# A change to a kernel

A Trainium2 kernel in raw Bass. Each change is traced through the code before it is run; then its result is given, and at the end why.

## The inputs

The reference program's inputs, by name, type and shape:

~~~text
x: float32 [4, 512, 512]
ctx_2048: float32 [4, 512, 512]
g_xattn: float32 [2]
g_ffn: float32 [2]
L0_xattn_Wi: float32 [1536, 16]
L0_xattn_bi: float32 [16]
L0_xattn_Wf: float32 [1536, 16]
L0_xattn_bf: float32 [16]
L0_xattn_ln_scale: float32 [512]
L0_ffn_gate_cp: float32 [8134]
L0_ffn_up_cp: float32 [8134]
L0_ffn_down_cp: float32 [8134]
L1_ffn_gate_w: float32 [2048, 512]
L1_ffn_up_w: float32 [2048, 512]
L1_ffn_down_w: float32 [512, 2048]
~~~

## The kernel

This version passes the check below. Parts that the changes do not touch are left out, as marked.

~~~python
from contextlib import ExitStack
import concourse.bass as bass
from concourse import mybir
import numpy as np
F32 = mybir.dt.float32
F16 = mybir.dt.float16
BF16 = mybir.dt.bfloat16
U32 = mybir.dt.uint32
U8 = mybir.dt.uint8
I32 = mybir.dt.int32
ALU = mybir.AluOpType
ACT = mybir.ActivationFunctionType
# ... lines 13 to 15 left out
P = 128
B, S, D = 4, 512, 512
NC = S // P
KD = D // P
TILES = B * NC
# ... lines 21 to 23 left out
INTER = 2048
KI = INTER // P
def scoped(nc, used):
    def sem(name):
        used.append(nc.alloc_semaphore(name))
        return used[-1]
# ... lines 30 to 32 left out
        self.eng, self.sem, self.it, self.per, self.n = eng, sem, it, per, 0
# ... lines 34 to 65 left out
    sem = scoped(nc, used)
# ... lines 67 to 84 left out
    ST = sb("ST", [P, NC, 6])
    MV = sb("MV", [P, B, NC, 2])
    SD = sb("SD", [P, B, NC])
    RS = sb("RS", [P, NC])
# ... lines 89 to 93 left out
    EPS = sb("EPS", [P, 3])
    T = [ps("T0")]
# ... lines 96 to 110 left out
    consts_in, tanh_ready, eps_ready = sem("a_consts_in"), sem("a_tanh"), sem("a_eps")
# ... lines 112 to 269 left out
            def spread(b):
                act.wait_ge(vr_ready, 2 * b + 2)
                nc.scalar.activation(VR[:, :], VR[:, :], ACT.Sqrt, scale=1.0 / DH, bias=EPS[:, 2:3]).then_inc(sv_ready, 1)
# ... lines 273 to 313 left out
            def transposes(b, first):
                for n in range(8 * b + first, 8 * b + first + 4):
                    src = xn_room[b % 2] if first == 0 else ctx_room[b]
                    if first:
                        pe.wait_ge(ctx_in[b], 16)
                    if n >= 6:
                        pe.wait_ge(t_taken, n - 5)
                    for c in range(NC):
                        if n % 8 == 0:
                            pe.wait_ge(xn_ready, b * NC + c + 1)
                        last = pe.transpose(ring[n % 6][:, c * P:(c + 1) * P], src[:, c, (n % 4) * P:(n % 4 + 1) * P], idf)
                    last.then_inc(t_ready, 1)
# ... lines 326 to 652 left out
RUNS = N_FLAT // P
RC = RUNS // P
SUB = 512
POLY = 4
# ... lines 657 to 664 left out
CLASSES = 8
PIECES = 5
# ... lines 667 to 671 left out
NF = N_RAW + MOMS
ROWS_C = INTER // CLASSES
def row_classes():
# ... lines 675 to 680 left out
    for c in range(CLASSES):
        rows = np.sort(by_knot[c * ROWS_C:(c + 1) * ROWS_C])
# ... lines 683 to 696 left out
CT_HIGH, CT_LOW, CT_AGAIN, CT_ROWS = 0, 32, 64, 64 + PIECES * POLY
def stacked(select):
    high = select.astype(np.float16)
    low = (select - high.astype(np.float64)).astype(np.float16)
    out = np.zeros((CT_ROWS, select.shape[1]), np.float16)
    for at, part in ((CT_HIGH, high), (CT_LOW, high), (CT_AGAIN, low)):
        out[at:at + PIECES * POLY] = part
    return out
def class_constants():
# ... lines 706 to 709 left out
    moments = np.zeros((D, CLASSES, 32))
    for c, (rows, knots, centre, regions, raw) in enumerate(row_classes()):
        at = slice(c * ROWS_C, (c + 1) * ROWS_C)
        phase = t[rows * D] - i[rows * D]
        for p in range(PIECES):
# ... lines 715 to 720 left out
            high = value[3].astype(np.float16).astype(np.float64)
# ... lines 722 to 732 left out
    moments = moments.reshape(KD, P, CLASSES * 32).transpose(1, 0, 2)
    index = ROW_ORDER.reshape(INTER // P, P).T
# ... lines 735 to 739 left out
def class_windows(cps):
    _, i = spline_grid()
    base = i.reshape(INTER, D)[ROW_ORDER, 0]
    at = np.clip(base[:, None] - 1 + np.arange(2 * POLY)[None, :], 0, N_CTRL - 1)
# ... lines 744 to 752 left out
def spline_constants():
    t, i = spline_grid()
    first = np.arange(RUNS) * P
# ... lines 756 to 769 left out
def windows(cp):
    _, i = spline_grid()
    base = i[np.arange(RUNS) * P][down_order()]
    at = np.clip(base[None, :] - 1 + np.arange(5)[:, None], 0, N_CTRL - 1)
    return np.ascontiguousarray(np.asarray(cp)[at].reshape(5, P, RC).transpose(1, 0, 2))
class SplineCoefficients:
    def __init__(self, nc, A, SCL, CO, scratch, stack):
        def sb(name, shape, dt=F32):
            return stack.enter_context(nc.sbuf_tensor(name, shape, dt))
        self.A, self.SCL, self.CO, self.scratch = A, SCL, CO, scratch
# ... lines 780 to 789 left out
        self.loaded, self.mx_ready, self.all_max, self.parts_ready, self.parts_stored, self.own = (
            nc.alloc_semaphore("k_" + n) for n in ("loaded", "mx", "all_max", "parts", "parts_stored", "own"))
    def load(self, sp):
        sp.dma_start(self.WIN[:, :, :], self.A["spline_windows"]).then_inc(self.loaded, 16)
        sp.dma_start(self.COEF[:, :, :, :],
                     self.A["spline_coefs"].rearrange("p (q m f) -> p q m f", q=2, m=4)).then_inc(self.loaded, 16)
        sp.dma_start(self.CPW[:, :, :, :], self.A["class_windows"]).then_inc(self.loaded, 16)
        sp.dma_start(self.CCOEF[:, :, :, :, :], self.A["class_coefs"].rearrange(
            "p (q n m k) -> p q n m k", q=PIECES, n=INTER // P, m=POLY)).then_inc(self.loaded, 16)
    def store(self, sp):
        sp.wait_ge(self.parts_ready, 3)
        for part in range(3):
# ... lines 802 to 807 left out
    def vector_steps(self, v):
        WIN, CPW, COEF, CCOEF, TMP, CF, CO, PB, MX, MXA, SC, SCL = (
# ... lines 810 to 814 left out
        v.wait_ge(self.loaded, 64)
# ... lines 816 to 819 left out
        for piece in range(2):
# ... lines 821 to 842 left out
        for t in range(2):
            step(v.tensor_scalar(CO[:, t, :, :], CO[:, t, :, :], SC[:, t:t + 1], None, ALU.mult))
# ... lines 845 to 849 left out
        step(v.tensor_tensor(CF[:, :, :, :], CF[:, :, :, :], PB[:, 0, :, :, :], ALU.subtract))
        v.tensor_copy(PB[:, 1, :, :, :], CF[:, :, :, :]).then_inc(parts_ready, 1)
        v.wait_ge(parts_ready, 2)
        yield
        step(v.tensor_tensor(CF[:, :, :, :], CF[:, :, :, :], PB[:, 1, :, :, :], ALU.subtract))
        v.tensor_copy(PB[:, 2, :, :, :], CF[:, :, :, :]).then_inc(parts_ready, 1)
CLASS_UNITS = 2 * INTER // SUB
# ... lines 857 to 868 stand in the diff
    sem = nc.alloc_semaphore
    NAT = sb("NAT", [P, KI, 2, D], F16)
    PW = sb("PW", [24, P])
    PWB = sb("PWB", [24, P], BF16)
    SEL = sb("SEL", [CT_ROWS, 2, CLASSES, NF], F16)
    CT = sb("CT", [CT_ROWS, 2, INTER], F16)
    MKC = sb("MKC", [NF, INTER // 4], I32)
    RH = W2[0:24, :, :, :].rearrange("p k a c -> p (k a c)").bitcast(BF16).rearrange("p (q a c) -> p q a c", q=RUNS // QW, a=2)
    MK = sb("MK", [P, RUNS // 4], I32)
    WF = sb("WF", [P, 4, SUB])
    ST = sb("STW", [P, TILES, 6])
    SD = sb("SDW", [P, TILES])
# ... lines 881 to 932 stand in the diff
            for u in range(UNITS_W):
                pool.wait_ge(wh_ready, u + 1)
                pool.tensor_tensor(weights(u, 1), WF[0:rows(u), u % 4, :], weights(u, 0), ALU.subtract).then_inc(wl_ready, 1)
        @block.scalar
        def _(act):
# ... lines 938 to 1073 stand in the diff
BLK = 32
QT = 1024
QTILES = D * INTER // (P * QT)
def rounded(v, own, src, val, mag, inv, nb):
    blocks = lambda a: a.rearrange("p (n k) -> p n k", k=BLK)
    wide = lambda a: a.unsqueeze(2).to_broadcast([P, nb, BLK])
    own.inc(v.tensor_tensor(blocks(val), blocks(src), wide(inv), ALU.mult))
    own.wait()
# ... lines 1082 to 1089 left out
    own.inc(v.tensor_tensor(val, val, mag, ALU.subtract))
# ... lines 1091 to 1105 left out
class WeightPeaks:
    def __init__(self, nc, A, AM, MXA, stack):
        self.raw, self.AM, self.MXA = A["ffn1_weights"], AM, MXA
        self.VAL = stack.enter_context(nc.sbuf_tensor("VALP", [P, 2, QT], F32))
        self.MX = stack.enter_context(nc.sbuf_tensor("MXQ", [P, 3], F32))
        self.raw_loaded = [nc.alloc_semaphore(f"p_raw{i}") for i in range(2)]
        self.peak_ready, self.mx_ready, self.all_max = (nc.alloc_semaphore("p_" + n) for n in ("peak", "mx", "all_max"))
# ... lines 1113 to 1129 left out
STEPS = KI
# ... lines 1131 to 1141 left out
    turned, last = [], -1
    for e in ended:
        last = max(e + 2, last + 1)
# ... lines 1145 to 1150 left out
class WeightQuantiser:
# ... lines 1152 to 1154 left out
    def place(self, nc, A, store, stack):
# ... lines 1156 to 1161 left out
        sem = nc.alloc_semaphore
# ... lines 1163 to 1167 left out
    def load(self, sp, n):
        if n >= Q_SLOTS:
            sp.wait_ge(self.ql_ready, n - Q_SLOTS + 1)
        sp.dma_start(self.VAL[:, n % Q_SLOTS, :], self.raw[n]).then_inc(self.raw_loaded[n % Q_SLOTS], 16)
# ... lines 1172 to 1177 left out
    def scales(self, v):
        n = [0]
        def step(ins):
            n[0] += 1
            ins.then_inc(self.scale_own, 1)
            v.wait_ge(self.scale_own, n[0])
        v.wait_ge(self.all_max, 1)
        step(v.tensor_scalar(self.MXA[:, :], self.MXA[:, :], 1e-30, None, ALU.max))
        step(v.tensor_scalar(self.SCQ[:, :].bitcast(U32), self.MXA[:, :].bitcast(U32), 0x7F800000, None, ALU.bitwise_and))
        step(v.reciprocal(self.SC[:, :], self.SCQ[:, :]))
        step(v.tensor_scalar(self.SC[:, :], self.SC[:, :], 8192.0, None, ALU.mult))
        step(v.tensor_scalar(self.AM[:, :, :], self.AM[:, :, :], 1.0 / 448.0, 1e-30, ALU.mult, ALU.max))
# ... lines 1190 to 1221 left out
    def low(self, pool, n):
        pool.wait_ge(self.qh_ready, n + 1)
        pool.tensor_tensor(self.Q[:, n % 2, 1, :], self.VAL[:, n % Q_SLOTS, :], self.Q[:, n % 2, 0, :],
                           ALU.subtract).then_inc(self.ql_ready, 1)
    def high(self, act, n):
        act.wait_ge(self.val_ready, n + 1)
        if n >= 2:
            act.wait_ge(self.stored[n % 2], 16 * (n // 2))
        self.nc.scalar.copy(self.Q[:, n % 2, 0, :], self.VAL[:, n % Q_SLOTS, :]).then_inc(self.qh_ready, 1)
    def turn(self, pe, n, banks, idh):
        pe.wait_ge(self.ql_ready, n + 1)
        for part in range(2):
            out = banks[part][:, :].bitcast(F16)
            for j in range(QT // P):
                at = j * P if n // QTILES < 2 else (j % KD) * 2 * P + (j // KD) * P
                last = pe.transpose(out[:, j * P:(j + 1) * P], self.Q[:, n % 2, part, at:at + P], idh)
            last.then_inc(self.tw_ready, 1)
    def turned(self, act, n, banks):
        for part in range(2):
            act.wait_ge(self.tw_ready, 2 * n + part + 1)
            self.nc.scalar.copy(self.Q[:, n % 2, part, :], banks[part][:, :].bitcast(F16)).then_inc(self.tw_taken, 1)
# ... lines 1243 to 1245 left out
class Features:
    def __init__(self, nc, A, X, MV, RS, idf, kept, stack):
        def sb(name, shape, dt=F32):
            return stack.enter_context(nc.sbuf_tensor(name, shape, dt))
        self.nc, self.A, self.X, self.MV, self.RS, self.idf, self.kept_at = nc, A, X, MV, RS, idf, kept
        self.XN = sb("XN0", [P, NC, D])
        self.XQ = sb("XQ0", [P, 2, KD, S], F16)
        self.MQ = sb("MQ0", [P, 2, 2, S], F16)
        self.CM = sb("CM0", [P, KD, CLASSES * 32], F16)
        self.F = [sb(f"F0{i}", [P, 2, CLASSES, S], F16) for i in range(2)]
        (self.cm_loaded, self.xq_kept, self.mq_kept, self.xn_ready, self.t_ready, self.xh_ready, self.xl_ready,
         self.m_ready, self.mh_ready, self.ml_ready) = (nc.alloc_semaphore("c_" + n) for n in (
             "cm", "xq_kept", "mq_kept", "xn", "t", "xh", "xl", "m", "mh", "ml"))
        self.f_loaded = [nc.alloc_semaphore(f"c_f{i}") for i in range(2)]
        self.taken = None
    def load(self, sp):
        sp.dma_start(self.CM[:, :, :], self.A["class_moments"].rearrange("p (k f) -> p k f", k=KD)).then_inc(self.cm_loaded, 16)
# ... lines 1263 to 1268 left out
    def keep_elements(self, sp, b):
        sp.wait_ge(self.xl_ready, b * KD + KD)
        sp.dma_start(self.kept_at[b % 2, 0:D].rearrange("(k p) a s -> p a k s", p=P), self.XQ[:, :, :, :]).then_inc(self.xq_kept, 16)
    def near_elements(self, sp, b):
        sp.wait_ge(self.xq_kept, 16 * (b + 1))
        for r in range(WINDOWS - 1):
            self.elements(sp, b, r)
    def keep_moments(self, sp, b):
        sp.wait_ge(self.ml_ready, b * 2 + 2)
        sp.dma_start(self.kept_at[b % 2, D:FEATURE_ROWS].rearrange("(m p) a s -> p m a s", p=P),
                     self.MQ[:, :, :, :]).then_inc(self.mq_kept, 16)
    def near_moments(self, sp, b):
        sp.wait_ge(self.mq_kept, 16 * (b + 1))
        self.elements(sp, b, WINDOWS - 1)
        sp.dma_start(self.F[b % 2][N_RAW:NF, :, :, :], self.kept_at[b % 2, D:FEATURE_ROWS].rearrange(
            "(c f) a s -> f a c s", f=32)[0:MOMS]).then_inc(self.f_loaded[b % 2], 16)
    def in_place(self, pe, b):
        pe.wait_ge(self.f_loaded[b % 2], 16 * (WINDOWS + 1) * (b // 2 + 1))
    def norm(self, v, b, cs):
        for c in cs:
            if b:
                v.wait_ge(self.t_ready, b * KD)
            n = b * NC + c
            v.tensor_scalar(self.XN[:, c, :], self.X[:, n, :], self.MV[:, n, 0:1], self.RS[:, n:n + 1],
                            ALU.subtract, ALU.mult).then_inc(self.xn_ready, 1)
    def high(self, act, b, ks, T):
        for k in ks:
            act.wait_ge(self.t_ready, b * KD + k + 1)
            self.nc.scalar.activation(self.XQ[:, 0, k, :], T[k % 2][:, :], ACT.Copy, scale=XS).then_inc(self.xh_ready, 1)
    def low(self, v, b, ks, T):
        for k in ks:
# ... lines 1300 to 1311 stand in the diff
    def t_free(self, pe):
# ... lines 1313 to 1335 stand in the diff
    sem = nc.alloc_semaphore
    F = features.F
    HL = sb("HL0", [P, KI, S], F16)
    HH = sb("HH0", [P, KI, S], F16)
    SG = sb("SG0", [P, 2, S])
    HM = sb("HM0", [P, 2, S])
    DS = sb("DS0", [P, 4])
    T, GU = ([stack.enter_context(nc.psum_tensor(f"F{n}{i}", [P, 512], F32)) for i in range(2)] for n in ("T", "G"))
    DN = [stack.enter_context(nc.psum_tensor(f"FD{i}", [P, 512], F32)) for i in range(NC)]
    w2_loaded = [sem(f"c_w2{i}") for i in range(2)]
    (g_ready, u_ready, sg_ready, hm_ready, hh_ready, hl_ready, dn_ready, x_added, ds_ready) = (sem("c_" + n) for n in (
        "g", "u", "sg", "hm", "hh", "hl", "dn", "x_added", "ds"))
    def pair(b, i):
        return ((GU, DN[0:2], DN[2:4])[i % 3]) if b == 0 else GU
    def stage_tiles(s):
        return range(sum(STAGE_TILES[0:s]), sum(STAGE_TILES[0:s + 1]))
    with nc.Block() as block:
        @block.sync
        def _(sp):
            sp.wait_ge(nat_stored, 16 * (KI // 4))
# ... lines 1356 to 1375 left out
        def _(pool):
            def step(b, i):
                pool.wait_ge(hh_ready, b * KI + i + 1)
                pool.tensor_tensor(HL[:, KI - 1 - i, :], HM[:, i % 2, :], HH[:, i, :], ALU.subtract).then_inc(hl_ready, 1)
            pool.wait_ge(idx_loaded, 16)
            pool.wait_ge(nat_stored, 16 * (KI // 4))
            for i in range(KI):
                pool.indirect_dma_start(W2[:, i, :, :].rearrange("p a c -> p (a c)"), None, natural,
                                        bass.IndirectOffsetOnAxis(ap=IDX[:, i:i + 1], axis=0)).then_inc(w2_loaded[2 * i // KI], 16)
            for s in range(STAGES):
                for i in range(STEPS):
                    at = s * STEPS + i
# ... lines 1388 to 1396 left out
        def _(act):
            def silu(b, i):
# ... lines 1399 to 1401 left out
                nc.scalar.activation(SG[:, i % 2, :], pair(b, i)[0][:, :], ACT.Silu, scale=DS[:, 0:1]).then_inc(sg_ready, 1)
            def high(b, i):
                act.wait_ge(hm_ready, b * KI + i + 1)
                nc.scalar.copy(HH[:, i, :], HM[:, i % 2, :]).then_inc(hh_ready, 1)
            act.wait_ge(ds_ready, 5)
            for i in range(KI):
                silu(0, i)
                if i:
                    high(0, i - 1)
            high(0, KI - 1)
            for s in range(STAGES):
                for i in range(STEPS):
                    at = s * STEPS + i
                    for n in range(Q_TILES):
                        if TURN_STEP[n] + 1 == at:
                            quantiser.turned(act, n, T)
                    if s + 2 < B:
                        if i == PREP_HOOKS[0] + 1:
                            features.high(act, s + 2, range(0, 2), T)
# ... lines 1421 to 1427 stand in the diff
                    if s + 1 < B:
                        silu(s + 1, i)
                        high(s + 1, i)
        @block.tensor
        def _(pe):
            def gate_up(b, i):
                c = i // (ROWS_C // P)
                banks, before = pair(b, i), 3 if b == 0 else 1
                rows, cols = slice(0, NF), slice(i * P, (i + 1) * P)
                if b or i >= before:
                    pe.wait_ge(sg_ready, b * KI + i - before + 1)
                for t in range(2):
                    if t == 1 and (b or i >= before):
                        pe.wait_ge(hm_ready, b * KI + i - before + 1)
                    for n, (lhs, rhs) in enumerate(((0, 0), (0, 1), (1, 0))):
                        last = pe.matmul(banks[t][:, :], GW[rows, t, lhs, cols], F[b % 2][rows, rhs, c, :],
# ... lines 1444 to 1455 left out
            for s in range(STAGES):
                for i in range(STEPS):
                    at = s * STEPS + i
# ... lines 1459 to 1469 left out
                    else:
                        c, part = divmod(i, 4)
                        if part == 0:
                            pe.wait_ge(x_added, (s - 1) * NC + c + 1)
                        for j in range(4 * part, 4 * part + 4):
                            if c == 0:
                                pe.wait_ge(hl_ready, s * KI + j + 1)
                            down(s, c, j)
                    if s + 2 < B:
                        if i == PREP_HOOKS[0]:
                            features.transposes(pe, s + 2, range(0, 2), T)
# ... lines 1481 to 1487 stand in the diff
                            quantiser.turn(pe, n, T, idh)
                            features.taken = quantiser.tw_taken, 2 * n + 2
        @block.vector
        def _(v):
            n_own = [0]
            def own(ins):
                n_own[0] += 1
                ins.then_inc(ds_ready, 1)
                v.wait_ge(ds_ready, n_own[0])
            def gated(b, i):
# ... lines 1498 to 1501 left out
                v.scalar_tensor_tensor(out=HM[:, i % 2, :], in0=pair(b, i)[1][:, :], scalar=DS[:, 1:2], in1=SG[:, i % 2, :],
                                       op0=ALU.mult, op1=ALU.mult).then_inc(hm_ready, 1)
            def low(i):
                v.wait_ge(hh_ready, i + 1)
                if i == KI // 2:
                    v.wait_ge(nat_stored, 16 * (KI // 4))
                v.tensor_tensor(HL[:, KI - 1 - i, :], HM[:, i % 2, :], HH[:, i, :], ALU.subtract).then_inc(hl_ready, 1)
# ... lines 1509 to 1518 left out
            chunks = quantiser.rounding(v)
            for i in range(KI):
                gated(0, i)
                if i:
                    low(i - 1)
            low(KI - 1)
            for s in range(STAGES):
                for i in range(STEPS):
                    at = s * STEPS + i
                    if s + 2 < B:
                        if i < 2:
                            features.norm(v, s + 2, range(2 * i, 2 * i + 2))
                        if i == PREP_HOOKS[0] + 1:
                            features.low(v, s + 2, range(0, 2), T)
# ... lines 1533 to 1539 stand in the diff
                        if i == STEPS - 1:
                            for c in range(NC):
                                add(s, c)
                        gated(s + 1, i)
                    elif i % 4 == 3:
                        add(s, i // 4)
AH, AC = 8, 64
# ... lines 1547 to 1555 left out
class Normaliser:
    def __init__(self, nc, X, stack, banks):
        def sb(name, shape, dt=F32):
            return stack.enter_context(nc.sbuf_tensor(name, shape, dt))
        self.X = X
# ... lines 1561 to 1567 left out
        (self.sum_ready, self.all_ready, self.r_ready, self.rep_taken, self.o_taken, self.x_added) = (
            nc.alloc_semaphore("d_" + n) for n in ("sum", "all", "r", "rep_taken", "o_taken", "x_added"))
    def spread(self, sp, g):
        sp.wait_ge(self.r_ready, g + 1)
        for q in range(2):
            if g:
                sp.wait_ge(self.rep_taken, 2 * g + q - 1)
            for par in range(2):
                row = 64 * q + 32 * par
                for at in range(AC * par, AC * (par + 1), 32):
                    sp.dma_start(self.RB[at:at + 32, q, :], self.R4[row:row + 32, :]).then_inc(self.rep_in[q], 16)
# ... lines 1579 to 1589 left out
    def inverse_sums(self, v, g):
# ... lines 1591 to 1594 left out
        v.reciprocal(self.R4[:, :], self.TB[:, :]).then_inc(self.r_ready, 1)
# ... lines 1596 to 1601 left out
class Tokens:
    def __init__(self, nc, X, idh, stack):
        def sb(name, shape, dt=F32):
            return stack.enter_context(nc.sbuf_tensor(name, shape, dt))
        self.nc, self.X, self.idh = nc, X, idh
        self.ROOM = sb("ROOM3", [P, NC, D])
        self.XN, self.XV, self.XM = (self.ROOM[:, i, :] for i in range(3))
        self.XQ = self.ROOM[:, 3, :].bitcast(F16).rearrange("p (a d) -> p a d", a=2)
# ... lines 1610 to 1614 left out
        self.ST = sb("ST3", [P, 6])
        self.MV = sb("MV3", [P, 2])
        self.SD = sb("SD3", [P, 1])
        self.EPS = sb("EPS3", [P, 1])
# ... lines 1619 to 1624 left out
    def high(self, act, tt):
        act.wait_ge(self.xv_ready, tt + 1)
        self.nc.scalar.copy(self.XQ[:, 0, :], self.XV).then_inc(self.xh_ready, 1)
# ... lines 1628 to 1633 left out
        for part in range(2):
# ... lines 1635 to 1637 left out
    def moments(self, v, tt):
        own = Tally(v, self.s_own, tt, S_OWN)
        own.inc(v.bn_stats(self.ST[:, :], self.X[:, ds(tt, 1), :]))
        own.wait()
        v.sem_inc(self.passed, 1)
        v.bn_aggr(self.MV[:, :], self.ST[:, :]).then_inc(self.mv_ready, 1)
        own.done()
    def prepare(self, v, tt):
        own = Tally(v, self.x_own, tt, X_OWN)
        XN, XV, XM, XA, XI, SD = self.XN, self.XV, self.XM, self.XA, self.XI, self.SD
# ... lines 1648 to 1669 left out
def attention_phase(nc, A, X, tg, idf, store, WH1, WL1, norm, tokens, stack):
    def sb(name, shape, dt=F32):
        return stack.enter_context(nc.sbuf_tensor(name, shape, dt))
    sem = nc.alloc_semaphore
# ... lines 1674 to 1680 left out
    ST = sb("ST2", [P, NC, 6])
    MV = sb("MV2", [P, NC, 2])
    SD = sb("SD2", [P, NC])
    RS = sb("RS2", [P, NC])
    NB = sb("NB2", [P, NC])
    EPS = tokens.EPS
    CM = sb("CM2", [P, B, 8])
# ... lines 1688 to 1706 left out
    half = [slice(0, AC), slice(AC, P)]
# ... lines 1708 to 1751 left out
            def low(b, cs):
                pool.wait_ge(qh_ready, b + 1)
                ins = pool.tensor_tensor(Q2[:, b % 2, 1, cs, :], XN[:, cs, :], Q2[:, b % 2, 0, cs, :], ALU.subtract)
                if cs.stop == NC:
                    ins.then_inc(ql_ready, 1)
# ... lines 1757 to 1813 left out
            def high(b, cs):
                act.wait_ge(xn_ready, b + 1)
                ins = nc.scalar.copy(Q2[:, b % 2, 0, cs, :], XN[:, cs, :])
                if cs.stop == NC:
                    ins.then_inc(qh_ready, 1)
# ... lines 1819 to 2019 left out
            def low(b, cs):
                v.wait_ge(cs_ready, b + 1)
                v.wait_ge(kh_ready, b + 1)
                ins = v.scalar_tensor_tensor(out=K2[:, b % 2, 1, cs, :], in0=CTX[b % 2][:, cs, :], scalar=CM[:, b, 4:5],
                                             in1=K2[:, b % 2, 0, cs, :], op0=ALU.mult, op1=ALU.subtract)
                if cs.stop == NC:
                    ins.then_inc(kl_ready, 1)
# ... lines 2027 to 2101 left out
    sem = nc.alloc_semaphore
# ... lines 2103 to 2116 left out
    T = [stack.enter_context(nc.psum_tensor(f"HT{i}", [P, 2, 4, P], F16)) for i in range(2)]
# ... lines 2118 to 2345 left out
        X = top.enter_context(nc.sbuf_tensor("X", [P, TILES, D], F32))
# ... lines 2347 to 2354 left out
        CO = top.enter_context(nc.sbuf_tensor("CO", [P, 2, INTER // P, PIECES * POLY], F32))
        store = nc.dram_tensor("quantised_weights", [Q_TILES, 2, P, QT], F16).ap()
        scratch = nc.dram_tensor("spline_scratch", [3, 2, 4, RUNS], BF16).ap()
        features_kept = nc.dram_tensor("features_kept", [2, FEATURE_ROWS, 2, S], F16).ap()
        natural = nc.dram_tensor("down_weights", [INTER, 2 * D], F16).ap()
# ... lines 2360 to 2373 left out
            nat_stored = nc.alloc_semaphore("nat_stored")
            IDX = weights.enter_context(nc.sbuf_tensor("IDX", [P, KI], I32))
            idx_loaded = nc.alloc_semaphore("idx_loaded")
# ... lines 2377 to 2412 left out
~~~

## The check

Each version is built for the chip and then run in the instruction-level simulator with its race detector on. The run must end, and the outputs must be finite and agree with the reference within bounds. A version can fail by a data race, a semaphore race, a deadlock, NaN or inf, wrong values, a read of memory that it has not written, or a refusal by the build. The simulator fills memory that was never written with NaN and refuses most reads of bytes that still belong to an earlier tile. The race detector takes semaphore waits and drains, with what follows from them, as order. Queue order serves between TensorE's matmuls and transposes, except in the row-tile case below; on another engine it does not order a compute instruction's write after an earlier compute instruction's read, whatever the distance. It also counts as data races, when nothing orders them, two engines on one PSUM bank and 32-partition quadrant, reads included; two matmuls from different row tiles of one tiling mode into one bank and quadrant; and two Pool instructions in which different Q7 cores both read or both write the same 16 partitions, the cores being counted from each operand's start partition. A wait on an engine's compute instruction covers its earlier compute instructions. Most reads of SBUF or PSUM bytes last written under another tensor's name are refused, padding included.

## Change 1, to the kernel above

~~~diff
--- before.py
+++ after.py
@@ -857,12 +857,15 @@
 DOWN_UNITS = RUNS // SUB
 UNITS_W = CLASS_UNITS + DOWN_UNITS
 QW = 2048
-MOMENT_UNIT = 3
-STATS_UNITS = (0, 1, 2, 4, 13, 15, 16, 17, 18, 19, 20, 21)
-SPREAD_UNIT = 5
-NORM_UNITS = (6, 7)
-SPLIT_UNITS = (9, 11)
-MOMENT_UNIT_1 = 14
+CHUNKS = 2 * INTER // SUB
+CHUNK_TURNS = (0, 1, 4, 7)
+TURNS = UNITS_W + CHUNKS // 2
+TURN_OF = [n for n in range(TURNS) if n not in CHUNK_TURNS]
+TURN_X = {4: (0, 0), 5: (0, 1), 6: (0, 2), 7: (0, 3), 16: (1, 0), 17: (1, 1), 18: (1, 2), 19: (1, 3)}
+MOMENT_X = {10: (0, 0, 0), 11: (0, 0, 1), 12: (0, 1, 0), 13: (0, 1, 1), 22: (1, 0, 0), 23: (1, 0, 1), 24: (1, 1, 0), 25: (1, 1, 1)}
+NORM_X = {1: ((0, 0), (0, 1)), 2: ((0, 2), (0, 3)), 12: ((1, 0),), 13: ((1, 1),), 14: ((1, 2),), 15: ((1, 3),)}
+STATS_X = {5: 4, 6: 5, 8: 6, 9: 7, 14: 8, 15: 9, 16: 10, 17: 11, 18: 12, 19: 13, 20: 14, 21: 15}
+SPREAD_X = {0: (0, NC), 11: (NC, 2 * NC), 23: (2 * NC, TILES)}
 def spline_phase(nc, A, X, CO, MV, RS, GW, W2, idf, scratch, natural, nat_stored, IDX, idx_loaded, features, quantiser, used, stack):
     def sb(name, shape, dt=F32):
         return stack.enter_context(nc.sbuf_tensor(name, shape, dt))
@@ -881,52 +884,56 @@
     EPS = sb("EPSW", [P, 1])
     PS = [stack.enter_context(nc.psum_tensor(f"SP{i}", [P, SUB], F32)) for i in range(6)]
     T = [stack.enter_context(nc.psum_tensor(f"ST{i}", [P, SUB], F32)) for i in range(2)]
-    loaded, pw_ready, rh_loaded = sem("b_loaded"), sem("b_pw"), sem("b_rh")
-    (ct_zero, ct_ready, ct_high, ct_rest, pp_ready, wf_copied, wf_selected, wh_ready, wl_ready, st_ready, mv_ready,
+    loaded, pw_loaded, pw_ready = sem("b_loaded"), sem("b_pw_loaded"), sem("b_pw")
+    rh_loaded = [sem(f"b_rh{q}") for q in range(RUNS // QW)]
+    (ct_zero, ct_high, ct_rest, filled, emptied, wf_copied, wf_selected, wh_ready, wl_ready, st_ready, mv_ready,
      sd_ready, eps_ready) = (sem("b_" + n) for n in (
-         "ct_zero", "ct", "ct_high", "ct_rest", "pp", "wf_copied", "wf_selected", "wh", "wl", "st", "mv", "sd", "eps"))
-    CHUNKS = 2 * INTER // SUB
+         "ct_zero", "ct_high", "ct_rest", "filled", "emptied", "wf_copied", "wf_selected", "wh", "wl", "st", "mv", "sd", "eps"))
     nc.clear_and_free_semaphores(used)
-    def chunk(j):
-        return PS[j % 6]
-    def unit(u):
-        return PS[2 * ((u + 1) % 3)], PS[2 * ((u + 1) % 3) + 1]
+    def banks(n):
+        return PS[2 * (n % 3)], PS[2 * (n % 3) + 1]
     def rows(u):
-        return NF if u < CLASS_UNITS else P
+        return P if u < DOWN_UNITS else NF
     def weights(u, part):
-        if u < CLASS_UNITS:
-            t, g = divmod(u, INTER // SUB)
-            return GW[0:NF, t, part, g * SUB:(g + 1) * SUB]
-        return NAT[:, u - CLASS_UNITS, part, :]
+        if u < DOWN_UNITS:
+            return NAT[:, u, part, :]
+        t, g = divmod(u - DOWN_UNITS, INTER // SUB)
+        return GW[0:NF, t, part, g * SUB:(g + 1) * SUB]
+    def chunk(n, half):
+        j = 2 * CHUNK_TURNS.index(n) + half
+        t, g = divmod(j, INTER // SUB)
+        return j, t, g
     with nc.Block() as block:
         @block.sync
         def _(sp):
-            sp.dma_start(SEL[:, :, :, :], A["class_select"].rearrange("r (a c f) -> r a c f", a=2, c=CLASSES)).then_inc(loaded, 16)
-            sp.dma_start(MKC[:, :], A["class_second"]).then_inc(loaded, 16)
-            sp.dma_start(PW[:, :], A["spline_powers"]).then_inc(loaded, 16)
-            features.load(sp)
+            sp.dma_start(PW[:, :], A["spline_powers"]).then_inc(pw_loaded, 16)
             for q in range(RUNS // QW):
                 cols = slice(q * QW, (q + 1) * QW)
                 for n, (part, _) in enumerate(PARTS):
                     sp.dma_start(RH[4 * n:4 * n + 4, q, :, :],
-                                 scratch[part, :, :, cols].rearrange("a m c -> m a c")).then_inc(rh_loaded, 16)
+                                 scratch[part, :, :, cols].rearrange("a m c -> m a c")).then_inc(rh_loaded[q], 16)
                 sp.dma_start(MK[:, q * QW // 4:(q + 1) * QW // 4],
-                             A["spline_second"][:, q * QW // 4:(q + 1) * QW // 4]).then_inc(rh_loaded, 16)
+                             A["spline_second"][:, q * QW // 4:(q + 1) * QW // 4]).then_inc(rh_loaded[q], 16)
+            features.load(sp)
+            sp.dma_start(SEL[:, :, :, :], A["class_select"].rearrange("r (a c f) -> r a c f", a=2, c=CLASSES)).then_inc(loaded, 16)
+            sp.dma_start(MKC[:, :], A["class_second"]).then_inc(loaded, 16)
+            sp.dma_start(IDX[:, :], A["class_rows"]).then_inc(idx_loaded, 16)
+            def keep_down(k):
+                sp.wait_ge(wl_ready, k + 4)
+                sp.dma_start(natural.rearrange("(k p) c -> p k c", p=P)[:, k:k + 4, :],
+                             NAT[:, k:k + 4, :, :].rearrange("p k a c -> p k (a c)")).then_inc(nat_stored, 16)
             features.keep_elements(sp, 0)
+            keep_down(0)
             features.near_elements(sp, 0)
+            keep_down(4)
             features.keep_moments(sp, 0)
             features.near_moments(sp, 0)
-            sp.dma_start(IDX[:, :], A["class_rows"]).then_inc(idx_loaded, 16)
-            for k in range(0, KI, 4):
-                sp.wait_ge(wl_ready, CLASS_UNITS + k + 4)
-                sp.dma_start(natural.rearrange("(k p) c -> p k c", p=P)[:, k:k + 4, :],
-                             NAT[:, k:k + 4, :, :].rearrange("p k a c -> p k (a c)")).then_inc(nat_stored, 16)
-                if k == 0:
-                    features.keep_elements(sp, 1)
-                    features.near_elements(sp, 1)
-                elif k == 4:
-                    features.keep_moments(sp, 1)
-                    features.near_moments(sp, 1)
+            keep_down(8)
+            keep_down(12)
+            features.keep_elements(sp, 1)
+            features.near_elements(sp, 1)
+            features.keep_moments(sp, 1)
+            features.near_moments(sp, 1)
         @block.gpsimd
         def _(pool):
             pool.memset(CT[:, :, :], 0.0).then_inc(ct_zero, 1)
@@ -938,136 +945,145 @@
             def high(u):
                 act.wait_ge(wf_selected, u + 1)
                 nc.scalar.copy(weights(u, 0), WF[0:rows(u), u % 4, :]).then_inc(wh_ready, 1)
+            u = 0
             act.wait_ge(eps_ready, 1)
-            act.wait_ge(mv_ready, NC)
-            nc.scalar.activation(SD[:, 0:NC], MV[:, 0:NC, 1], ACT.Sqrt, bias=EPS[:, 0:1]).then_inc(sd_ready, 1)
-            act.wait_ge(ct_zero, 1)
-            for j in range(CHUNKS):
-                act.wait_ge(ct_ready, j + 1)
-                t, g = divmod(j, INTER // SUB)
-                nc.scalar.copy(CT[CT_HIGH:CT_HIGH + PIECES * POLY, t, g * SUB:(g + 1) * SUB],
-                               chunk(j)[0:PIECES * POLY, :]).then_inc(ct_high, 1)
-            features.high(act, 0, range(0, KD), T)
-            for u in range(UNITS_W):
-                act.wait_ge(pp_ready, u + 1)
-                if u >= 4:
-                    act.wait_ge(wl_ready, u - 3)
-                nc.scalar.copy(WF[0:rows(u), u % 4, :], unit(u)[0][0:rows(u), :]).then_inc(wf_copied, 1)
-                if u:
-                    high(u - 1)
-                if u == MOMENT_UNIT:
-                    features.high_moments(act, 0, T)
-                if u == SPREAD_UNIT:
-                    act.wait_ge(mv_ready, 2 * NC)
-                    nc.scalar.activation(SD[:, NC:2 * NC], MV[:, NC:2 * NC, 1], ACT.Sqrt, bias=EPS[:, 0:1]).then_inc(sd_ready, 1)
-                if u in SPLIT_UNITS:
-                    half = SPLIT_UNITS.index(u)
-                    if half == 0:
+            for n in range(TURNS):
+                if n in SPREAD_X:
+                    first, end = SPREAD_X[n]
+                    act.wait_ge(mv_ready, end)
+                    nc.scalar.activation(SD[:, first:end], MV[:, first:end, 1], ACT.Sqrt, bias=EPS[:, 0:1]).then_inc(sd_ready, 1)
+                act.wait_ge(filled, n + 1)
+                if n in CHUNK_TURNS:
+                    act.wait_ge(ct_zero, 1)
+                    for half in range(2):
+                        j, t, g = chunk(n, half)
+                        nc.scalar.copy(CT[CT_HIGH:CT_HIGH + PIECES * POLY, t, g * SUB:(g + 1) * SUB],
+                                       banks(n)[half][0:PIECES * POLY, :]).then_inc(ct_high, 1)
+                else:
+                    if u >= 4:
+                        act.wait_ge(wl_ready, u - 3)
+                    nc.scalar.copy(WF[0:rows(u), u % 4, :], banks(n)[0][0:rows(u), :]).then_inc(wf_copied, 1)
+                    if u:
+                        high(u - 1)
+                    u += 1
+                if n in TURN_X:
+                    b, k = TURN_X[n]
+                    if b and k == 0:
                         act.wait_ge(features.xq_kept, 16)
-                    features.high(act, 1, range(2 * half, 2 * half + 2), T)
-                if u == MOMENT_UNIT_1:
-                    act.wait_ge(features.mq_kept, 16)
-                    features.high_moments(act, 1, T)
+                    features.high(act, b, [k], T)
+                if n in MOMENT_X:
+                    b, m, part = MOMENT_X[n]
+                    if part:
+                        if b and m == 0:
+                            act.wait_ge(features.mq_kept, 16)
+                        features.high_moments(act, b, [m], T)
             high(UNITS_W - 1)
-            act.wait_ge(mv_ready, TILES)
-            nc.scalar.activation(SD[:, 2 * NC:TILES], MV[:, 2 * NC:TILES, 1], ACT.Sqrt, bias=EPS[:, 0:1]).then_inc(sd_ready, 1)
         @block.tensor
         def _(pe):
-            for j in range(CHUNKS):
-                t, g = divmod(j, INTER // SUB)
-                if j >= 6:
-                    pe.wait_ge(ct_rest, 2 * (j - 5))
-                for n in range(SUB // P):
-                    last = pe.transpose(chunk(j)[0:PIECES * POLY, n * P:(n + 1) * P], CO[:, t, g * (SUB // P) + n, :], idf)
-                last.then_inc(ct_ready, 1)
-            features.transposes(pe, 0, range(0, 2), T)
-            features.transposes(pe, 0, range(2, 4), T)
-            pe.wait_ge(loaded, 16 * 3)
-            for u in range(UNITS_W):
-                banks = unit(u)
-                if u == MOMENT_UNIT - 1:
-                    pe.wait_ge(features.cm_loaded, 16)
-                    features.moments(pe, 0, T)
-                if u in SPLIT_UNITS:
-                    half = SPLIT_UNITS.index(u)
-                    features.transposes(pe, 1, range(2 * half, 2 * half + 2), T)
-                if u == MOMENT_UNIT_1:
-                    features.moments(pe, 1, T)
-                if u >= 3:
-                    pe.wait_ge(wf_selected, u - 2)
-                if u < CLASS_UNITS:
-                    t, g = divmod(u, INTER // SUB)
-                    pe.wait_ge(ct_rest, (8, 12, 16)[min(u, 2)])
+            u = 0
+            for n in range(TURNS):
+                if n in TURN_X:
+                    b, k = TURN_X[n]
+                    features.transposes(pe, b, [k], T)
+                if n in MOMENT_X:
+                    b, m, part = MOMENT_X[n]
+                    if b == m == part == 0:
+                        pe.wait_ge(features.cm_loaded, 16)
+                    features.moments(pe, b, m, range(2 * part, 2 * part + 2), T)
+                if n >= 3:
+                    pe.wait_ge(emptied, n - 2)
+                pair = banks(n)
+                if n in CHUNK_TURNS:
+                    for half in range(2):
+                        j, t, g = chunk(n, half)
+                        for i in range(SUB // P):
+                            last = pe.transpose(pair[half][0:PIECES * POLY, i * P:(i + 1) * P], CO[:, t, g * (SUB // P) + i, :], idf)
+                    last.then_inc(filled, 1)
+                    continue
+                if u < DOWN_UNITS:
+                    q, i = divmod(u, QW // SUB)
+                    if u == 0:
+                        pe.wait_ge(pw_ready, 1)
+                    if i == 0:
+                        pe.wait_ge(rh_loaded[q], 16 * 7)
                     for piece in range(2):
-                        for n in range(SUB // ROWS_C):
-                            c = g * (SUB // ROWS_C) + n
-                            last = pe.matmul(banks[piece][0:NF, n * ROWS_C:(n + 1) * ROWS_C], SEL[:, piece, c, :],
+                        last = pe.matmul(pair[piece][:, :], PWB[:, :], RH[:, q, piece, i * SUB:(i + 1) * SUB],
+                                         start=True, stop=True)
+                else:
+                    t, g = divmod(u - DOWN_UNITS, INTER // SUB)
+                    if u == DOWN_UNITS:
+                        pe.wait_ge(loaded, 16 * 2)
+                        pe.wait_ge(ct_rest, 2 * CHUNKS)
+                    for piece in range(2):
+                        for i in range(SUB // ROWS_C):
+                            c = g * (SUB // ROWS_C) + i
+                            last = pe.matmul(pair[piece][0:NF, i * ROWS_C:(i + 1) * ROWS_C], SEL[:, piece, c, :],
                                              CT[:, t, c * ROWS_C:(c + 1) * ROWS_C], start=True, stop=True)
-                else:
-                    q, n = divmod(u - CLASS_UNITS, QW // SUB)
-                    if u == CLASS_UNITS:
-                        pe.wait_ge(pw_ready, 1)
-                        pe.wait_ge(rh_loaded, 16 * 7 * (RUNS // QW))
-                    for piece in range(2):
-                        last = pe.matmul(banks[piece][:, :], PWB[:, :], RH[:, q, piece, n * SUB:(n + 1) * SUB],
-                                         start=True, stop=True)
-                last.then_inc(pp_ready, 1)
+                last.then_inc(filled, 1)
+                u += 1
         @block.vector
         def _(v):
             v.memset(EPS[:, :], 1e-5).then_inc(eps_ready, 1)
+            n_eps = 1
+            def spread(m):
+                first, end = SPREAD_X[m]
+                v.wait_ge(st_ready, end)
+                for n in range(first, end):
+                    v.bn_aggr(MV[:, n, :], ST[:, n, :]).then_inc(mv_ready, 1)
             for n in range(NC):
                 v.bn_stats(ST[:, n, :], X[:, n, :]).then_inc(st_ready, 1)
-            v.wait_ge(st_ready, NC)
-            for n in range(NC):
-                v.bn_aggr(MV[:, n, :], ST[:, n, :]).then_inc(mv_ready, 1)
-            v.wait_ge(ct_zero, 1)
-            for j in range(CHUNKS):
-                if j == 6:
-                    features.low(v, 0, range(0, 2), T)
-                if j == 2:
-                    v.wait_ge(sd_ready, 1)
-                    v.reciprocal(RS[:, 0:NC], SD[:, 0:NC]).then_inc(eps_ready, 1)
-                    v.wait_ge(eps_ready, 2)
-                    features.norm(v, 0, range(NC))
-                v.wait_ge(ct_high, j + 1)
-                t, g = divmod(j, INTER // SUB)
-                n, cols = PIECES * POLY, slice(g * SUB, (g + 1) * SUB)
-                v.tensor_tensor(CT[CT_LOW:CT_LOW + n, t, cols], chunk(j)[0:n, :], CT[CT_HIGH:CT_HIGH + n, t, cols],
-                                ALU.subtract).then_inc(ct_rest, 1)
-                v.tensor_copy(CT[CT_AGAIN:CT_AGAIN + n, t, cols], CT[CT_HIGH:CT_HIGH + n, t, cols]).then_inc(ct_rest, 1)
-            features.low(v, 0, range(2, 4), T)
-            v.wait_ge(loaded, 16 * 3)
+            spread(0)
+            quantiser.scales(v)
+            v.wait_ge(pw_loaded, 16)
             v.tensor_copy(PWB[:, :], PW[:, :]).then_inc(pw_ready, 1)
-            for u in range(UNITS_W):
-                if u == CLASS_UNITS:
-                    v.wait_ge(rh_loaded, 16 * 7 * (RUNS // QW))
-                v.wait_ge(wf_copied, u + 1)
-                v.wait_ge(pp_ready, u + 1)
-                at = u % (INTER // SUB) if u < CLASS_UNITS else u - CLASS_UNITS
-                mask = (MKC if u < CLASS_UNITS else MK)[:, :].bitcast(U8)[:, at * SUB:(at + 1) * SUB]
-                v.copy_predicated(WF[0:rows(u), u % 4, :], mask, unit(u)[1][0:rows(u), :]).then_inc(wf_selected, 1)
-                if u == MOMENT_UNIT:
-                    features.low_moments(v, 0, T)
-                if u in STATS_UNITS:
-                    n = STATS_UNITS.index(u) + NC
-                    v.bn_stats(ST[:, n, :], X[:, n, :]).then_inc(st_ready, 1)
-                    if n in (2 * NC - 1, TILES - 1):
-                        v.wait_ge(st_ready, n + 1)
-                        for m in range(NC if n < 2 * NC else 2 * NC, n + 1):
-                            v.bn_aggr(MV[:, m, :], ST[:, m, :]).then_inc(mv_ready, 1)
-                if u in NORM_UNITS:
-                    half = NORM_UNITS.index(u)
-                    if half == 0:
-                        v.wait_ge(sd_ready, 2)
-                        v.reciprocal(RS[:, NC:2 * NC], SD[:, NC:2 * NC]).then_inc(eps_ready, 1)
-                        v.wait_ge(eps_ready, 3)
-                    features.norm(v, 1, range(2 * half, 2 * half + 2))
-                if u in SPLIT_UNITS:
-                    half = SPLIT_UNITS.index(u)
-                    features.low(v, 1, range(2 * half, 2 * half + 2), T)
-                if u == MOMENT_UNIT_1:
-                    features.low_moments(v, 1, T)
-            quantiser.scales(v)
+            u = 0
+            for n in range(TURNS):
+                pair = banks(n)
+                if n in CHUNK_TURNS:
+                    for half in range(2):
+                        j, t, g = chunk(n, half)
+                        size, cols = PIECES * POLY, slice(g * SUB, (g + 1) * SUB)
+                        v.wait_ge(ct_high, j + 1)
+                        ins = v.tensor_tensor(CT[CT_LOW:CT_LOW + size, t, cols], pair[half][0:size, :],
+                                              CT[CT_HIGH:CT_HIGH + size, t, cols], ALU.subtract)
+                        if half:
+                            ins.then_inc(emptied, 1)
+                        v.tensor_copy(CT[CT_AGAIN:CT_AGAIN + size, t, cols], CT[CT_HIGH:CT_HIGH + size, t, cols]).then_inc(ct_rest, 2)
+                else:
+                    v.wait_ge(wf_copied, u + 1)
+                    if u < DOWN_UNITS:
+                        q, i = divmod(u, QW // SUB)
+                        if i == 0:
+                            v.wait_ge(rh_loaded[q], 16 * 7)
+                        mask = MK[:, :].bitcast(U8)[:, u * SUB:(u + 1) * SUB]
+                    else:
+                        if u == DOWN_UNITS:
+                            v.wait_ge(loaded, 16 * 2)
+                        at = (u - DOWN_UNITS) % (INTER // SUB)
+                        mask = MKC[:, :].bitcast(U8)[:, at * SUB:(at + 1) * SUB]
+                    v.copy_predicated(WF[0:rows(u), u % 4, :], mask, pair[1][0:rows(u), :]).then_inc(wf_selected, 1)
+                    v.sem_inc(emptied, 1)
+                    u += 1
+                if n in SPREAD_X and n:
+                    spread(n)
+                if n in NORM_X:
+                    if n - 1 in SPREAD_X:
+                        first, end = SPREAD_X[n - 1]
+                        v.wait_ge(sd_ready, n_eps)
+                        v.reciprocal(RS[:, first:end], SD[:, first:end]).then_inc(eps_ready, 1)
+                        n_eps += 1
+                        v.wait_ge(eps_ready, n_eps)
+                    for b, c in NORM_X[n]:
+                        features.norm(v, b, [c])
+                if n in TURN_X:
+                    b, k = TURN_X[n]
+                    features.low(v, b, [k], T)
+                if n in MOMENT_X:
+                    b, m, part = MOMENT_X[n]
+                    if part:
+                        features.low_moments(v, b, [m], T)
+                if n in STATS_X:
+                    v.bn_stats(ST[:, STATS_X[n], :], X[:, STATS_X[n], :]).then_inc(st_ready, 1)
             v.wait_ge(sd_ready, 3)
             v.reciprocal(RS[:, 2 * NC:TILES], SD[:, 2 * NC:TILES]).then_inc(eps_ready, 1)
             v.wait_ge(eps_ready, 4)
@@ -1300,12 +1316,12 @@
             v.wait_ge(self.xh_ready, b * KD + k + 1)
             v.scalar_tensor_tensor(out=self.XQ[:, 1, k, :], in0=T[k % 2][:, :], scalar=XS, in1=self.XQ[:, 0, k, :],
                                    op0=ALU.mult, op1=ALU.subtract).then_inc(self.xl_ready, 1)
-    def high_moments(self, act, b, T):
-        for m in range(2):
+    def high_moments(self, act, b, ms, T):
+        for m in ms:
             act.wait_ge(self.m_ready, b * 2 + m + 1)
             self.nc.scalar.activation(self.MQ[:, m, 0, :], T[m][:, :], ACT.Copy, scale=MS).then_inc(self.mh_ready, 1)
-    def low_moments(self, v, b, T):
-        for m in range(2):
+    def low_moments(self, v, b, ms, T):
+        for m in ms:
             v.wait_ge(self.mh_ready, b * 2 + m + 1)
             v.scalar_tensor_tensor(out=self.MQ[:, m, 1, :], in0=T[m][:, :], scalar=MS, in1=self.MQ[:, m, 0, :],
                                    op0=ALU.mult, op1=ALU.subtract).then_inc(self.ml_ready, 1)
@@ -1313,23 +1329,26 @@
         if self.taken:
             pe.wait_ge(*self.taken)
     def transposes(self, pe, b, ks, T):
-        self.t_free(pe)
         pe.wait_ge(self.xn_ready, b * NC + NC)
         for k in ks:
+            if k < 2:
+                self.t_free(pe)
+            else:
+                pe.wait_ge(self.xl_ready, b * KD + k - 1)
             for c in range(NC):
                 last = pe.transpose(T[k % 2][:, c * P:(c + 1) * P], self.XN[:, c, k * P:(k + 1) * P], self.idf)
             last.then_inc(self.t_ready, 1)
-        self.taken = self.xl_ready, b * KD + ks[-1] + 1
-    def moments(self, pe, b, T):
-        self.t_free(pe)
-        self.taken = self.ml_ready, b * 2 + 2
+        if k >= 1:
+            self.taken = self.xl_ready, b * KD + k + 1
+    def moments(self, pe, b, m, ks, T):
         pe.wait_ge(self.xl_ready, b * KD + KD)
-        for m in range(2):
-            for k in range(KD):
-                for part in range(2):
-                    last = pe.matmul(T[m][:, :], self.CM[:, k, m * P:(m + 1) * P], self.XQ[:, part, k, :],
-                                     start=(k == 0 and part == 0), stop=(k == KD - 1 and part == 1))
+        for k in ks:
+            for part in range(2):
+                last = pe.matmul(T[m][:, :], self.CM[:, k, m * P:(m + 1) * P], self.XQ[:, part, k, :],
+                                 start=(k == 0 and part == 0), stop=(k == KD - 1 and part == 1))
+        if k == KD - 1:
             last.then_inc(self.m_ready, 1)
+            self.taken = self.ml_ready, b * 2 + m + 1
 def ffn0_phase(nc, A, X, tg, idh, GW, W2, natural, nat_stored, IDX, idx_loaded, features, SCL, quantiser, stack):
     def sb(name, shape, dt=F32):
         return stack.enter_context(nc.sbuf_tensor(name, shape, dt))
@@ -1421,7 +1440,7 @@
                         if i == PREP_HOOKS[1] + 1:
                             features.high(act, s + 2, range(2, 4), T)
                         if i == PREP_HOOKS[2] + 1:
-                            features.high_moments(act, s + 2, T)
+                            features.high_moments(act, s + 2, range(2), T)
                     for n in range(Q_TILES):
                         if ROUNDED_STEP[n] + 1 == at:
                             quantiser.high(act, n)
@@ -1481,7 +1500,8 @@
                         if i == PREP_HOOKS[1]:
                             features.transposes(pe, s + 2, range(2, 4), T)
                         if i == PREP_HOOKS[2]:
-                            features.moments(pe, s + 2, T)
+                            for m in range(2):
+                                features.moments(pe, s + 2, m, range(KD), T)
                     for n in range(Q_TILES):
                         if TURN_STEP[n] == at:
                             features.t_free(pe)
@@ -1533,7 +1553,7 @@
                         if i == PREP_HOOKS[1] + 1:
                             features.low(v, s + 2, range(2, 4), T)
                         if i == PREP_HOOKS[2] + 1:
-                            features.low_moments(v, s + 2, T)
+                            features.low_moments(v, s + 2, range(2), T)
                     for n in range(CHUNK_STEP.count(at)):
                         next(chunks)
                     if s + 1 < B:
~~~

### Trace

1. Hunks, in order.
 - Constants: the per-unit hooks become per-turn tables `CHUNK_TURNS`, `TURN_X`, `MOMENT_X`, `NORM_X`, `STATS_X`, `SPREAD_X`.
 - Phase setup: `rh_loaded` becomes one semaphore per q. `filled` and `emptied` replace `ct_ready` and `pp_ready`. `banks(n)` replaces `chunk` and `unit`. Down units now come before class units.
 - sync: loads are reordered, and `keep_down(k)` is interleaved with the feature stores.
 - scalar: a single loop over turns, with the Sqrt steps at the top of turns 0, 11 and 23.
 - tensor: one loop over turns, waiting on `emptied`.
 - vector: one loop. `quantiser.scales` moves early, `then_inc(ct_rest, 2)` is new, and so is `v.sem_inc(emptied, 1)`.
 - Features: `high_moments`/`low_moments` take `ms`, `transposes` waits per k, and `moments` is split by m and ks. The ffn0 callers are adapted.

2. Sizes. `CLASS_UNITS` = 2*2048/512 = 8. With one value per D*INTER grid point (as `i.reshape(INTER, D)` suggests), RUNS = 8192 and `DOWN_UNITS` = 16. Then `UNITS_W` = 24, `CHUNKS` = 8 and `TURNS` = 28. Four turns are chunk turns, each with two chunks, so j covers 0..7. Units map as n=2→u0, 3→u1, 5→u2, 6→u3, and n→u=n-4 from n=8. Turn 20 is u=16, the first class unit, and turn 27 is u=23. `NAT[:, u]` has 16 slots for u 0..15. The counts fit.

3. Banks: `banks(n)` uses PS pair n%3. Turn 5 refills the pair of turn 2 after `pe.wait_ge(emptied, 3)`. `emptied` rises once per turn, from a `tensor_tensor` at half 1 in turns 0, 1, 4 and 7, otherwise from `v.sem_inc(emptied, 1)`. Does that `sem_inc` cover the `copy_predicated` that reads `pair[1]`? The Trainium skill's PSUM page warns that an increment on a trailing sequencer instruction is no completion signal, so on the chip this is a weak release. In the check, a wait on an engine's compute instruction covers its earlier compute ones. Whether `sem_inc` counts as such an instruction is not shown. The suspicion stays open as a possible race.

4. Chunks: ACT waits `ct_zero`, copies both halves and raises `ct_high`. Vector waits `ct_high, j + 1`, writes the LOW rows, then the AGAIN rows with `then_inc(ct_rest, 2)`. The total is 8*2 = 16, and the tensor engine waits `2 * CHUNKS` = 16 at u=16. The `tensor_copy` follows the `tensor_tensor` on the same engine, so its wait covers both. An increment of 2 on a compute instruction departs from the overview's "by 1". No printed line shows the builder refusing it.

5. RH loads: each q has 6 or more part DMAs plus the mask, and the wait is `16 * 7`. The old total was `16 * 7 * (RUNS // QW)`, so 7 per q agrees. `loaded` now has two DMAs, SEL and MKC, and the waits say `16 * 2`. PW has its own wait of 16. All of these close.

6. First turns for tile group 0. Vector issues `spread(0)` before its loop: st 4, then mv 4. ACT turn 0 waits mv 4 and Sqrt raises sd to 1. Vector turn 1 waits `sd_ready, 1`, takes the reciprocal, raises eps to 2 and norms c 0 and 1. Turn 2 norms c 2 and 3. The tensor engine at turn 4 waits `xn_ready` 4, which vector turn 2 meets. Vector turn 2 needs `wf_copied` 1 from ACT turn 2, which needs `filled` 3. That chain ends.

7. Transposes: k=2 at turn 6 waits `xl_ready` 1, raised in vector turn 4. k=3 at turn 7 waits 2, raised in turn 5. Moments at turn 10 wait `xl_ready` 4, raised in vector turn 7, so T[0] has been read by then. m=0 is finished at turn 11 and ACT and vector take it in turn 11. m=1 uses T[1], whose reader k=3 is covered by the same xl 4. These close for b=0.

8. Is the Sqrt of turn 11 fed in time? ACT at the top of turn 11 runs
 `if n in SPREAD_X: first, end = SPREAD_X[n]; act.wait_ge(mv_ready, end)` with end = 2*NC = 8. Only after that do `act.wait_ge(filled, 12)` and the copy raising `wf_copied` run. Before turn 11, ACT has copied u 0..6, so `wf_copied` = 7.
 `mv_ready` is raised only in vector's `spread(m)`. `spread(0)` gave 4. The next call is `if n in SPREAD_X and n: spread(n)` in turn 11, and it stands below the same turn's
 `v.wait_ge(wf_copied, u + 1)`, here u = 7, so 8.

9. The state at that point, by hand. Vector finishes turn 10 with u = 7. The stats of turns 5, 6, 8 and 9 have brought `st_ready` to 8, so the statistics are not what is missing. Vector turn 11 waits `wf_copied` ≥ 8 and sees 7. ACT turn 11 waits `mv_ready` ≥ 8 and sees 4. The eighth `wf_copied` lies behind ACT's wait in its stream, and the fifth to eighth `mv_ready` lie behind vector's wait. Each engine takes its stream in order, so neither moves.

10. Can something else raise either count? Pool's printed lines touch `ct_zero`, `wh_ready` and `wl_ready`. Sync waits on `wl_ready`, `xl_ready` and others but raises only DMA semaphores. The tensor engine raises `filled`, `t_ready` and `m_ready`. The old code avoided the cycle: its Sqrt for tiles 4 to 7 stood after the unit's copy, and the last one stood after the loop. Turn 23 has the same shape: ACT waits mv 16 while vector's `spread(23)` sits behind `wf_copied` 20. The cycle is therefore independent of timing.

11. Remaining places. `quantiser.scales(v)` now waits `all_max` at the start of the phase; its increment is in left-out lines. The loop tail expects `sd_ready` 3 and eps 4, which is consistent but not reached. In the ffn0 callers, `range(2)` and the m loop keep the old order. `t_free` is absent from `moments`, and the `xl_ready` 4 wait stands in for it.

12. Weighing: the cycle between ACT and vector at turn 11 occurs on every schedule. The `sem_inc` release from turn 5 on is met earlier in time, but it counts only if the detector separates it from the preceding `copy_predicated`. The increment of 2 is a minor build doubt. The forecast is a hang at turn 11, with scalar stuck on `mv_ready` and vector on `wf_copied`.

Verdict before the run: it deadlocks (chance of passing: 3 in 100).

### Result

The version failed with a data race.

~~~text
PsumBankConflict: PSUM bank conflict (core 0): PE WRITE(SP1) and the earlier DVE READ(SP1) both use PSUM bank 1, partitions 0-31, and nothing orders them: the earlier instruction is DVE instruction #398 and engine PE is only synchronized with DVE instructions through #396.
Prior Instruction I-3724 : DVE CopyPredicated wait:S[b_wf_copied]>=4 out=[dt.float32@WF_set+1536:[[2048, 128], [1, 512]]] in=[dt.uint8@MK_set+1536:[[8192, 128], [1, 512]], dt.float32@SP1_set:[[512, 128], [1, 512]]]  update:S[b_wf_selected]++1
Current Instruction I-3518 :  PE Matmult out=[dt.float32@SP1_set:[[512, 128], [1, 512]]] in=[dt.bfloat16@W0D_set+6656:[[16384, 24], [1, 512]], dt.bfloat16@PWB_set:[[128, 24], [1, 128]]] start_tensor_calc=True stop_tensor_calc=True tile_size=(32, 128) tile_position=(0, 0)  update:S[b_filled]++1
~~~

## Trying a fix

Step 3: turn 9's Matmult refills `SP1` after `emptied` 7, whose trailing `v.sem_inc` leaves turn 6's `CopyPredicated` (#398) uncovered; PE knows #396. The increment needs completion behind it. Steps 8 to 10 hold, so `spread` moves too. Lost `t_free` waits could miss `quantiser.tw_taken`; they return.

~~~diff
--- before.py
+++ after.py
@@ -1039,4 +1039,6 @@
             u = 0
             for n in range(TURNS):
+                if n in SPREAD_X and n:
+                    spread(n)
                 pair = banks(n)
                 if n in CHUNK_TURNS:
@@ -1063,8 +1065,7 @@
                         mask = MKC[:, :].bitcast(U8)[:, at * SUB:(at + 1) * SUB]
                     v.copy_predicated(WF[0:rows(u), u % 4, :], mask, pair[1][0:rows(u), :]).then_inc(wf_selected, 1)
+                    v.wait_ge(wf_selected, u + 1)
                     v.sem_inc(emptied, 1)
                     u += 1
-                if n in SPREAD_X and n:
-                    spread(n)
                 if n in NORM_X:
                     if n - 1 in SPREAD_X:
@@ -1330,4 +1331,5 @@
             pe.wait_ge(*self.taken)
     def transposes(self, pe, b, ks, T):
+        self.t_free(pe)
         pe.wait_ge(self.xn_ready, b * NC + NC)
         for k in ks:
@@ -1342,4 +1344,6 @@
             self.taken = self.xl_ready, b * KD + k + 1
     def moments(self, pe, b, m, ks, T):
+        if m == 0:
+            self.t_free(pe)
         pe.wait_ge(self.xl_ready, b * KD + KD)
         for k in ks:
~~~

`wf_selected` reaches `u + 1` only when the predicated copy completes, so `emptied` now carries that read to the tensor engine. `spread(11)` and `spread(23)` need only statistics from turns up to 9 and 21, so ACT's Sqrt is fed before vector waits for its copy. The restored `t_free` calls wait on earlier turns only, and m = 1 is exempt so that ffn0 does not wait on its own later step. A fault in left-out lines or later phases remains possible. Chance of passing: 82 in 100.

The patched version passed the check.

The pass confirms that `wait_ge(wf_selected, u + 1)` before `v.sem_inc(emptied, 1)` closes the reported race, and the patched version ran to its end in the simulator; it was not run on a chip. This cures the fault. Vector now waits for each predicated copy to finish. The entry `t_free` adds more order than needed: at turn 7 it asks `xl_ready` 3, where T[1] needs 2. The `spread` and `t_free` hunks were not tested alone.

## Why change 1 failed

The PSUM page of the Trainium skill gives the rule: a sequencer instruction's increment waits only for the dispatch of earlier engine work, not for its completion. Before the change the tensor engine waited on `wf_selected`, raised by `copy_predicated` itself. Turns 5, 6 and 8 were covered by `xn_ready` 4, `xl_ready` 1 and `xl_ready` 2; the next refill had no such wait.

A second rule concerns the cycle of steps 8 to 10: with in-order streams, two waits deadlock when each one's count is raised only behind the other. Before the change, the Sqrt for tiles 4 to 7 stood after unit 5's copy, and vector ran their `bn_aggr` in unit 4; the last Sqrt stood after the loop.

A chip would be exposed to the race too: a matmul write meeting a VectorE read in one bank and quadrant raises `PSUM_COLLISION` and can return wrong data. How often the timing overlaps was not run.

The trace in hindsight. Step 3 found the place, then left it open: "Whether `sem_inc` counts as such an instruction is not shown." The page it cited names semaphore ops as sequencer instructions. Step 12 ranked it under the hang and dated it "from turn 5 on". Listing the tensor engine's other waits on vector shows turns 5, 6 and 8 covered and turn 9 bare, before the hang at turn 11.

The cycle of steps 8 to 10 holds in the printed code. The race was reported first, so no run showed the hang; the patched version calls `spread` above the wait on `wf_copied`.

One sentence of step 11 does not hold in general: "`t_free` is absent from `moments`, and the `xl_ready` 4 wait stands in for it." In ffn0 `quantiser.turn` also writes T, and its caller then sets `features.taken` to `tw_taken`, which `xl_ready` does not cover. The k >= 2 transposes dropped `t_free` too. Whether a turn falls between those hooks depends on left-out tables; the patched version restores the wait.

To carry over. When a buffer's release moves to a standalone semaphore increment, treat it as no completion of the engine instruction before it, unless the same stream first passes a wait that covers that instruction, such as one on its own semaphore, or drains the engine. Otherwise, for each refill look for another wait that covers the last reader. Rank faults by turn: the first refill without such a wait comes before a later certain hang.
